# A change to a kernel

A Trainium2 kernel in Tile for eight cores. Each change is traced through the code before it is run; then its result is given, and at the end why.

## The inputs

From the reference program:

~~~python
kernel_name = 'mk_vit_tower_d1_tok_img256_r4_304ad4'
~~~

The reference program's inputs, by name, type and shape, before any split over the cores:

~~~text
x: bfloat16 [4, 64, 64, 64]
L0_tok_conv1_w: bfloat16 [16, 64]
L0_tok_conv1_b: bfloat16 [16]
L0_tok_bn_gamma: bfloat16 [16]
L0_tok_bn_beta: bfloat16 [16]
L0_tok_bn_mean: bfloat16 [16]
L0_tok_bn_var: bfloat16 [16]
L0_tok_conv2_w: bfloat16 [9, 16]
L0_tok_conv2_b: bfloat16 [9]
L0_attn_Wq: bfloat16 [64, 64]
L0_attn_bq: bfloat16 [64]
L0_attn_Wk: bfloat16 [64, 64]
L0_attn_bk: bfloat16 [64]
L0_attn_Wv: bfloat16 [64, 64]
L0_attn_bv: bfloat16 [64]
L0_ffn_router_w: bfloat16 [32, 64]
L0_ffn_router_b: bfloat16 [32]
L0_ffn_W1: bfloat16 [32, 64, 16]
L0_ffn_b1: bfloat16 [32, 16]
L0_ffn_W2: bfloat16 [32, 16, 64]
L0_ffn_b2: bfloat16 [32, 64]
~~~

## The kernel

This version passes the check below.

~~~python
import numpy as np
import ml_dtypes
import concourse.bass as bass
from concourse import mybir
from concourse.libnrt import (
    PhysicalAddress,
    get_dma_mask_from_physical,
    logical_to_physical_core_id,
)
BF = mybir.dt.bfloat16
F32 = mybir.dt.float32
I32 = mybir.dt.int32
AF = mybir.ActivationFunctionType
OP = mybir.AluOpType
AX = mybir.AxisListType.X
ET = mybir.EngineType
BIG = 1e30
S4_LIMIT = (56.0 / 8.0) ** 4
G0_LIMIT = 14.0 ** 2
EPS = 1e-5
NP = 30
LAG = 2
def input_shard_spec():
    return {"x": (("core_a", "core_b"), None, None, None)}
def _consts():
    p = np.arange(128)
    ident = (p[:, None] == p[None, :]).astype(np.float32)
    def shift(d):
        m = np.zeros((128, 128), np.float32)
        for a in range(128):
            b = a + d
            if 0 <= b < 128 and a // 64 == b // 64:
                m[a, b] = 1.0
        return m
    expand = np.zeros((128, 512), np.float32)
    for e in range(32):
        expand[64 + e, e * 16:(e + 1) * 16] = -BIG
        expand[96 + e, e * 16:(e + 1) * 16] = 1.0
    later = np.zeros((128, 512 + 128), np.float32)
    for e in range(32):
        later[96 + e, (e + 1) * 16:512] = -BIG
        later[96 + e, 512 + e] = 1.0
        later[96 + e, 512 + e + 1:544] = -BIG
        later[64 + e, 512 + e] = -BIG
    c = np.concatenate([ident, shift(-1), shift(1), expand, later], axis=1)
    return c.astype(ml_dtypes.bfloat16)
def kernel(tc, ins, outs):
    nc = tc.nc
    out = outs[0]
    x = ins["x"]
    cf_d = nc.inline_tensor(np.tile(np.eye(32, dtype=np.float32), (1, 4)), name="cf32")
    cb_d = nc.inline_tensor(_consts(), name="cbf")
    stage = nc.dram_tensor("stage", [16 * 8 * 2 * 4096], BF)
    pools = [
        tc.tile_pool(name="sb", bufs=1),
        tc.tile_pool(name="wk", bufs=2),
        tc.tile_pool(name="ps", bufs=2, space=bass.MemoryType.PSUM),
    ]
    sb, wk, ps = [p.__enter__() for p in pools]
    def T(name, shape, dt=BF):
        return sb.tile(shape, dt, name=name)
    xC = T("xC", [64, 64, 64])
    xB = T("xB", [128, 16, 64])
    c1T = T("c1T", [64, 32])
    w2s = T("w2s", [9, 17])
    bn = T("bn", [32, 5])
    rp = T("rp", [32, 128], F32)
    cb = T("cb", [128, 1536])
    wqk = T("wqk", [64, 2, 64])
    bq = T("bq", [64, 1])
    wv = T("wv", [128, 64])
    bvb = T("bvb", [128, 64])
    rwT = T("rwT", [64, 32])
    rbb = T("rbb", [128, 32])
    W1x = T("W1x", [128, 640])
    b1b = T("b1b", [128, 512])
    W2s = T("W2s", [128, 5, 64])
    eps = T("eps", [128, 1], F32)
    junk = T("junk", [128, 512])
    c2w = T("c2w", [9, 4, 32])
    wdT = T("wdT", [128, 9, 68])
    ones = T("ones", [128, 1], F32)
    dum = T("dum", [128, 1], F32)
    mhalf = T("mhalf", [128, 4], F32)
    nc.vector.memset(bn[:, 0:1], 1.0)
    nc.vector.memset(bn[:, 1:2], 0.0)
    nc.vector.memset(bn[:, 2:3], 1.0)
    nc.gpsimd.memset(bn[:, 3:5], 0.0)
    nc.gpsimd.memset(W2s[:, 4, :], 0.0)
    nc.vector.memset(c1T[:], 0.0)
    nc.vector.memset(eps[:], EPS)
    nc.vector.memset(junk[:], 0.0)
    def bnv(i):
        return bn[0:16, i:i + 1]
    def bsrc(k):
        return ins["L0_tok_" + k].rearrange("(o z) -> o z", z=1)
    xf = x[0]
    nc.sync.dma_start(xC[:, 0:32, :], xf[:, 0:32, :])
    nc.scalar.dma_start(xC[:, 32:64, :], xf[:, 32:64, :])
    nc.gpsimd.dma_start(rp[:], cf_d[:, :])
    nc.gpsimd.dma_start(bnv(3), bsrc("conv1_b"))
    nc.sync.dma_start(c1T[:, 0:16], ins["L0_tok_conv1_w"].rearrange("o c -> c o"))
    nc.scalar.dma_start(bnv(0), bsrc("bn_var"))
    nc.gpsimd.dma_start(bnv(4), bsrc("bn_mean"))
    nc.sync.dma_start(bnv(1), bsrc("bn_gamma"))
    nc.scalar.dma_start(w2s[:, 0:16], ins["L0_tok_conv2_w"][:, :])
    nc.gpsimd.dma_start(bnv(2), bsrc("bn_beta"))
    pid = nc.sync.partition_id()
    half = nc.sync.snap(pid % 2)
    for a in range(2):
        nc.sync.dma_start(
            xB[a * 64:(a + 1) * 64, :, :],
            xf[bass.ds(half * 32 + a * 16, 16), :, :].rearrange("t h w -> h t w"),
        )
    nc.scalar.dma_start(w2s[:, 16:17], ins["L0_tok_conv2_b"].rearrange("(k z) -> k z", z=1))
    nc.gpsimd.dma_start(cb[:, 0:384], cb_d[:, 0:384])
    nc.sync.dma_start(wqk[:, 0, :], ins["L0_attn_Wq"][:, :])
    nc.sync.dma_start(wqk[:, 1, :], ins["L0_attn_Wk"][:, :])
    nc.gpsimd.dma_start(bq[:], ins["L0_attn_bq"].rearrange("(o z) -> o z", z=1))
    for z in range(2):
        nc.gpsimd.dma_start(wv[64 * z:64 * z + 64, :], ins["L0_attn_Wv"][:, :])
    nc.sync.dma_start(bvb[:], ins["L0_attn_bv"].rearrange("(z k) -> z k", z=1).to_broadcast([128, 64]))
    nc.sync.dma_start(rwT[:], ins["L0_ffn_router_w"].rearrange("e d -> d e"))
    nc.sync.dma_start(rbb[:], ins["L0_ffn_router_b"].rearrange("(z k) -> z k", z=1).to_broadcast([128, 32]))
    nc.sync.dma_start(cb[64:128, 384:1536], cb_d[64:128, 384:1536])
    nc.sync.dma_start(W1x[0:64, 0:512].rearrange("d (e h) -> d e h", h=16), ins["L0_ffn_W1"].rearrange("e d h -> d e h"))
    nc.sync.dma_start(b1b[96:128, :], ins["L0_ffn_b1"].rearrange("(z e) h -> z (e h)", z=1).to_broadcast([32, 512]))
    nc.sync.dma_start(W2s[:, 0:4, :], ins["L0_ffn_W2"].rearrange("(j e) h d -> (e h) j d", j=4))
    nc.sync.dma_start(W2s[0:32, 4, :], ins["L0_ffn_b2"][:, :])
    ident = cb[:, 0:128]
    sh_m = {-1: cb[:, 128:256], 0: cb[:, 0:128], 1: cb[:, 256:384]}
    nc.scalar.activation(dum[:], eps[:], AF.Sqrt)
    nc.gpsimd.memset(mhalf[:], -0.5)
    nc.vector.memset(c2w[:], 0.0)
    nc.vector.memset(wdT[:], 0.0)
    nc.vector.memset(ones[:], 1.0)
    nc.gpsimd.memset(W1x[0:64, 512:640], 0.0)
    def warm(n):
        j_ps = ps.tile([128, 512], F32, name="j_ps", tag="m")
        for _ in range(n):
            nc.tensor.matmul(j_ps[:], junk[:, 0:128], junk[:], start=True, stop=True)
    manual = tc.manual_schedule(engines={ET.PE, ET.Activation, ET.DVE})
    manual.__enter__()
    warm(7)
    sd = T("sd", [32, 1], F32)
    nc.scalar.activation(sd[:], bn[:, 0:1], AF.Sqrt, bias=eps[0:32])
    dmn = T("dmn", [32, 1], F32)
    nc.vector.tensor_tensor(dmn[:], bn[:, 3:4], bn[:, 4:5], OP.subtract)
    sb2 = T("sb2", [32, 2], F32)
    nc.vector.reciprocal(sd[:], sd[:])
    nc.vector.tensor_tensor(sb2[:, 0:1], bn[:, 1:2], sd[:], OP.mult)
    nc.vector.scalar_tensor_tensor(sb2[:, 1:2], dmn[:], sb2[:, 0:1], bn[:, 2:3], OP.mult, OP.add)
    sbp = ps.tile([128, 2], F32, name="sbp", tag="m")
    nc.tensor.matmul(sbp[:], rp[:], sb2[:], start=True, stop=True)
    sbr = T("sbr", [128, 2], F32)
    nc.vector.tensor_copy(sbr[:], sbp[:])
    y_sb = T("y_sb", [128, 16, 2, 64])
    for hh in range(2):
        y_ps = ps.tile([128, 16, 32], F32, name="y_ps", tag="o")
        for g in range(4):
            nc.tensor.matmul(
                y_ps[32 * g:32 * g + 32].rearrange("p w h -> p (w h)"),
                c1T[:],
                xC[:, hh * 32:hh * 32 + 32, 16 * g:16 * g + 16].rearrange("c h w -> c w h"),
                start=True, stop=True, tile_position=(0, 32 * g),
            )
        nc.scalar.activation(
            y_sb[:, :, 0, hh * 32:hh * 32 + 32], y_ps[:],
            AF.Relu, bias=sbr[:, 1:2], scale=sbr[:, 0:1],
        )
        nc.vector.tensor_copy(y_sb[:, :, 1, hh * 32:hh * 32 + 32], y_sb[:, :, 0, hh * 32:hh * 32 + 32])
    nc.vector.tensor_copy(
        c2w[:, :, 0:17], w2s[:].rearrange("k (g o) -> k g o", g=1).to_broadcast([9, 4, 17]))
    w_ps = ps.tile([128, 16], BF, name="w_ps", tag="m")
    nc.tensor.transpose(w_ps[:, 0:9], c2w[:].rearrange("k g o -> k (g o)"), ident[0:9, 0:9])
    c2T = T("c2T", [128, 9])
    nc.vector.tensor_copy(c2T[:], w_ps[:, 0:9])
    wd_ps = [ps.tile([128, 2, 512], F32, name="wd_ps", tag="S") for _ in range(2)]
    for wl in range(16):
        for g in range(4):
            nc.tensor.matmul(
                wd_ps[g // 2][:, g % 2, wl * 9:wl * 9 + 9],
                y_sb[32 * g:32 * g + 17, wl, :, :].rearrange("p a h -> p (a h)"),
                c2T[32 * g:32 * g + 17, :],
                start=True, stop=True, tile_position=(32 * g, 0),
            )
    wdT4 = wdT[:].rearrange("p (i j) w -> p j i w", j=3)
    for gp in range(2):
        src = wd_ps[gp][:, :, 0:144].rearrange("p g (w i j) -> p j i g w", i=3, j=3)
        for j in range(3):
            s0 = 2 + 32 * gp + j - 1
            args = (wdT4[:, j, :, s0:s0 + 32].rearrange("p i (g w) -> p i g w", w=16), src[:, j])
            if (j + gp) % 2:
                nc.scalar.copy(*args)
            else:
                nc.vector.tensor_copy(*args)
    wdS = T("wdS", [128, 2, 204])
    for q, i in enumerate((0, 2)):
        sh_ps = ps.tile([128, 204], F32, name="sh_ps", tag="m")
        nc.tensor.matmul(sh_ps[:], sh_m[i - 1], wdT[:, 3 * i:3 * i + 3, :].rearrange("p a w -> p (a w)"), start=True, stop=True)
        nc.scalar.copy(wdS[:, q, :], sh_ps[:])
    def wslice(i, j):
        if i == 1:
            return wdT[:, 3 + j:4 + j, 2:66]
        return wdS[:, i // 2, j * 68 + 2:j * 68 + 66].rearrange("p (a w) -> p a w", a=1)
    wT = T("wT", [64, 2, 2, 64])
    AA = T("AA", [128, 128])
    AT = T("AT", [64, 64])
    g08 = T("g08", [128, 1], F32)
    nrm = T("nrm", [64, 2], F32)
    fli = T("fli", [1, 1], I32)
    def weights():
        tq = ps.tile([64, 2, 64], BF, name="tq", tag="m")
        for z in range(2):
            nc.tensor.transpose(tq[:, z, :], wqk[:, z, :], ident[0:64, 0:64])
        for z in range(2):
            nc.scalar.copy(wT[:, :, z, :], tq[:])
        wq2 = wT[:, 0, :, :].rearrange("p a d -> p (a d)")
        wk2 = wT[:, 1, :, :].rearrange("p a d -> p (a d)")
        a_ps = ps.tile([128, 260], F32, name="a_ps", tag="m")
        nc.tensor.matmul(a_ps[:, 0:128], wq2, wk2, start=True, stop=True)
        nc.tensor.matmul(a_ps[:, 192:193], wk2, bq[:], start=True, stop=True)
        nc.tensor.matmul(a_ps[0:64, 128:192], wT[:, 1, 0, :], wT[:, 0, 0, :], start=True, stop=True)
        nc.scalar.copy(AA[:], a_ps[:, 0:128])
        nc.scalar.activation(g08[:], a_ps[:, 192:193], AF.Copy, scale=0.125)
        nc.scalar.copy(AT[:], a_ps[0:64, 128:192])
        n_ps = ps.tile([64, 64], F32, name="n_ps", tag="m")
        nc.tensor.matmul(n_ps[:], AT[:], AT[:], start=True, stop=True)
        nsq = T("nsq", [64, 64], F32)
        nc.scalar.activation(nsq[:], n_ps[:], AF.Square, accum_out=nrm[:, 0:1])
        nc.scalar.activation(nrm[:, 1:2], g08[0:64], AF.Square, scale=8.0)
        f_ps = ps.tile([1, 2], F32, name="f_ps", tag="m")
        nc.tensor.matmul(f_ps[:], ones[0:64], nrm[:], start=True, stop=True)
        return f_ps
    def flags(f_ps):
        flf = T("flf", [1, 2], F32)
        nc.vector.tensor_scalar(flf[:, 0:1], f_ps[:, 0:1], S4_LIMIT, None, OP.is_gt)
        nc.vector.tensor_scalar(flf[:, 1:2], f_ps[:, 1:2], G0_LIMIT, None, OP.is_gt)
        nc.vector.tensor_tensor(fli[:], flf[:, 0:1], flf[:, 1:2], OP.max)
    xh = T("xh", [128, 16, 64])
    xr = T("xr", [128, 16, 64])
    cc_cm = tc.collective(
        replica_groups=[list(range(8))],
        shared_outs=[xr[:], stage[:]],
        sems=6,
    )
    cc = cc_cm.__enter__()
    def route(arm, r):
        node = arm.node_id_4 & 1
        base = arm.logical - arm.logical % 8
        ph = logical_to_physical_core_id(base + r, node, trn_type="TRN2")
        pa = PhysicalAddress.from_phys(ph)
        return pa, get_dma_mask_from_physical(arm.pa.phys, ph)
    def send(hf):
        sl = slice(hf * 8, hf * 8 + 8)
        for arm in tc.SwitchCoreId([ET.Pool], n=256):
            pa, mask = route(arm, (arm.logical % 8) ^ 1)
            cc.remote_dma(
                xr[:, sl, :], xh[:, sl, :], remote_sem=cc.sems[hf],
                pid=pa.pnc, routing_id=pa.rid, dma_engine_mask=mask,
            )
    def recv(hf):
        sl = slice(hf * 8, hf * 8 + 8)
        for arm in tc.SwitchCoreId([ET.Pool], n=256):
            pa, mask = route(arm, (arm.logical % 8) ^ 1)
            cc.wait_inc(cc.sems[hf], bin(mask).count("1"), acquire=[xr[:, sl, :]])
    CH = [(0, 4), (4, 4), (8, 4), (12, 4)]
    outv = out.rearrange("b (k a t h) w -> (b k a) t (h w)", k=2, a=2, t=16)
    y_all = T("y_all", [128, 16, 64])
    def gather(c):
        t0, nt = CH[c]
        tsl = slice(t0, t0 + nt)
        st = stage[t0 * 65536:(t0 + nt) * 65536].rearrange("(r a t h w) -> r a t h w", r=8, a=2, t=nt, w=64)
        for arm in tc.SwitchCoreId([ET.Pool, ET.SP], n=256):
            r = arm.logical % 8
            if r == 0:
                inc = 0
                for q in range(1, 8):
                    node = arm.node_id_4 & 1
                    base = arm.logical - arm.logical % 8
                    pq = logical_to_physical_core_id(base + q, node, trn_type="TRN2")
                    inc += bin(get_dma_mask_from_physical(pq, arm.pa.phys)).count("1")
                for a in range(2):
                    nc.sync.dma_start(
                        outv[a, tsl, :].rearrange("t (h w) -> h t w", w=64),
                        y_all[64 * a:64 * a + 64, tsl, :],
                    )
                cc.wait_inc(cc.sems[2 + c], inc, acquire=[stage[t0 * 65536:(t0 + nt) * 65536]])
                nc.sync.dma_start(
                    outv[2:16, tsl, :].rearrange("r t e -> r (t e)"),
                    st[1:8].rearrange("r a t h w -> (r a) (t h w)"),
                )
            else:
                pa, mask = route(arm, 0)
                cc.remote_dma(
                    st[r].rearrange("a t h w -> a h t w"),
                    y_all[:, tsl, :], remote_sem=cc.sems[2 + c],
                    pid=pa.pnc, routing_id=pa.rid, dma_engine_mask=mask,
                )
    hres = T("hres", [128, 16, 64], F32)
    xT = T("xT", [128, 16, 128])
    Va = T("Va", [128, 32, 65])
    G = T("G", [128, 16, 128])
    osb = T("osb", [128, 16, 65], F32)
    nc.gpsimd.memset(Va[:, :, 64:65], 1.0)
    nc.gpsimd.memset(osb[:], 0.0)
    def bc(ap, n, m=64):
        return ap.rearrange("p (t z) -> p t z", z=1).to_broadcast([128, n, m])
    def transposes(src, hf, base, act):
        k0 = base // 2 + 4 * hf
        tp = ps.tile([128, 4, 128], BF, name="tp", tag="m")
        for k in range(4):
            s = 8 * hf + 2 * k
            nc.tensor.transpose(tp[:, k, :], src[:, s:s + 2, :].rearrange("p t d -> p (t d)"), ident)
        if act:
            nc.scalar.copy(xT[:, k0:k0 + 2, :], tp[:, 0:2, :])
            nc.vector.tensor_copy(xT[:, k0 + 2:k0 + 4, :], tp[:, 2:4, :])
        else:
            nc.vector.tensor_copy(xT[:, k0:k0 + 4, :], tp[:])
    def values(hf, base):
        k0 = base // 2 + 4 * hf
        vp = [ps.tile([128, 4, 64], F32, name="vp", tag="m") for _ in range(2)]
        for k in range(4):
            for r in range(2):
                rs = slice(64 * r, 64 * r + 64)
                nc.tensor.matmul(vp[r][:, k, :], xT[rs, k0 + k, :], wv[rs, :], start=True, stop=True, tile_position=(64 * r, 0))
        Vv = Va[:, 2 * k0:2 * k0 + 8, 0:64].rearrange("p (k r) d -> p r k d", r=2)
        for r in range(2):
            nc.vector.tensor_tensor(
                Vv[:, r], vp[r][:],
                bvb[:].rearrange("p (a d) -> p a d", a=1).to_broadcast([128, 4, 64]), OP.add)
    def queries(hf, c, act):
        gp = [ps.tile([128, 2, 128], F32, name="gp", tag="m") for _ in range(2)]
        t0 = 8 * hf + 4 * c
        Gv = G[:, t0:t0 + 4, :].rearrange("p (k r) q -> p r k q", r=2)
        k0 = t0 // 2
        for r in range(2):
            rs = slice(64 * r, 64 * r + 64)
            nc.tensor.matmul(
                gp[r][:].rearrange("p k q -> p (k q)"), AA[rs, :],
                xT[rs, k0:k0 + 2, :].rearrange("p k q -> p (k q)"), start=True, stop=True, tile_position=(64 * r, 0))
        for r in range(2):
            args = (Gv[:, r], gp[r][:])
            if act and r == 0:
                nc.scalar.activation(*args, AF.Identity, bias=g08[:], scale=0.125)
            else:
                nc.vector.tensor_scalar(*args, 0.125, g08[:], OP.mult, OP.add)
    ORDER = [(1, 1), (1, 0), (0, 1), (0, 0), (2, 1), (2, 0), (1, 2), (0, 2), (2, 2)]
    POOL = ((1, 2), (2, 2))
    def products(hf, which, prs):
        t0 = hf * 8
        for i, j in ORDER:
            if ((i, j) in POOL) != which:
                continue
            pr = prs[(i, j)] = wk.tile([128, 8, 64], BF, name="pr", bufs=18)
            eng = nc.gpsimd if which else nc.vector
            eng.tensor_tensor(pr[:], xB[:, t0:t0 + 8, :], wslice(i, j).to_broadcast([128, 8, 64]), OP.mult)
            yield
    def accumulate(prs):
        h_ps = ps.tile([128, 8, 64], F32, name="h_ps", tag="o")
        for n, (i, j) in enumerate(ORDER):
            lo, hi = (0, 64) if j == 1 else ((0, 63) if j == 0 else (1, 64))
            ol = lo - (j - 1)
            nc.tensor.matmul(
                h_ps[:, :, ol:ol + hi - lo], sh_m[1 - i], prs[(i, j)][:, :, lo:hi],
                start=(n == 0), stop=(n == 8), skip_group_check=True,
            )
        return h_ps
    def centre(h_ps, n):
        nmu = wk.tile([128, n], F32, name="nmu")
        nc.vector.tensor_reduce(nmu[:], h_ps, AX, OP.add)
        nc.vector.tensor_scalar(nmu[:], nmu[:], -1.0 / 64, None, OP.mult)
        xc = wk.tile([128, n, 64], BF, name="xc")
        nc.vector.tensor_tensor(xc[:], h_ps, bc(nmu[:], n), OP.add)
        return xc
    P = {}
    o_t = {}
    def qk(c, u):
        t0, nt = CH[c]
        m = 4 // nt
        s = ps.tile([128, 2, 512], F32, name="s", tag="S")
        for k in range(m):
            for r in range(2):
                rs = slice(64 * r, 64 * r + 64)
                nc.tensor.matmul(
                    s[:, r, k * 512 // m:(k + 1) * 512 // m], xT[rs, u * m + k, :],
                    G[rs, t0:t0 + nt, :].rearrange("p t q -> p (t q)"), start=True, stop=True, tile_position=(64 * r, 0))
        p = wk.tile([128, 2, 512], BF, name="p", bufs=NP)
        nc.scalar.activation(p[:], s[:], AF.Exp)
        P[(c, u)] = p
    def pv(c, u):
        t0, nt = CH[c]
        m = 4 // nt
        if u == 0:
            o_t[c] = [ps.tile([128, nt, 65], F32, name="o_ps", tag="o") for _ in range(2)]
        p = P.pop((c, u))
        for k in range(m):
            for z in range(2):
                for t in range(nt):
                    for r in range(2):
                        rs = slice(64 * r, 64 * r + 64)
                        q0 = (k * nt + t) * 128
                        nc.tensor.matmul(
                            o_t[c][r][:, t, :], p[rs, z, q0:q0 + 128], Va[rs, 2 * (u * m + k) + z, :],
                            start=(u == 0 and k == 0 and z == 0 and t == 0), stop=(u * m + k == 15 and z == 1),
                            tile_position=(64 * r, 0), skip_group_check=True)
    def bias1():
        nc.gpsimd.tensor_copy(W1x[64:96, 0:512], cb[64:96, 384:896])
        nc.gpsimd.tensor_copy(W1x[64:128, 512:640], cb[64:128, 1408:1536])
        nc.gpsimd.tensor_tensor(W1x[96:128, 0:512], b1b[96:128, :], cb[96:128, 384:896], OP.mult)
        nc.gpsimd.tensor_tensor(W1x[96:128, 0:512], W1x[96:128, 0:512], cb[96:128, 896:1408], OP.add)
    def ffn(c, last):
        t0, nt = CH[c]
        tsl = slice(t0, t0 + nt)
        o = osb[:, tsl, :]
        for r in range(2):
            nc.vector.tensor_tensor(o, o, o_t[c][r][:], OP.add)
        li = wk.tile([128, nt], F32, name="li")
        nc.vector.reciprocal(li[:], o[:, :, 64])
        h2 = wk.tile([128, nt, 64], F32, name="h2")
        nmu = wk.tile([128, nt], F32, name="nmu2")
        for t in range(nt):
            nc.vector.scalar_tensor_tensor(
                h2[:, t, :], o[:, t, 0:64], li[:, t:t + 1], hres[:, t0 + t, :], OP.mult, OP.add, accum_out=nmu[:, t:t + 1])
        nc.vector.tensor_scalar(nmu[:], nmu[:], -1.0 / 64, None, OP.mult)
        xc = wk.tile([128, nt, 64], BF, name="xc2")
        nc.vector.tensor_tensor(xc[:], h2[:], bc(nmu[:], nt), OP.add)
        sq = wk.tile([128, nt, 64], F32, name="sq2")
        var = wk.tile([128, nt], F32, name="var2")
        std = wk.tile([128, nt], F32, name="std")
        rs = wk.tile([128, nt], F32, name="rs2")
        if not last:
            yield
        X2 = wk.tile([128, nt, 128], BF, name="X2")
        tp = ps.tile([64, nt, 128], BF, name="tp2", tag="m")
        for t in range(nt):
            nc.tensor.transpose(tp[:, t, :], xc[:, t, :], ident)
        if last:
            nc.scalar.activation(sq[:], xc[:], AF.Square)
            nc.vector.tensor_reduce(var[:], sq[:], AX, OP.add)
            nc.scalar.copy(X2[0:64], tp[:])
            nc.scalar.activation(std[:], var[:], AF.Sqrt, bias=eps[:], scale=1.0 / 64)
        else:
            nc.gpsimd.tensor_tensor(sq[:], xc[:], xc[:], OP.mult)
            nc.vector.tensor_copy(X2[0:64], tp[:])
            yield
            nc.vector.tensor_reduce(var[:], sq[:], AX, OP.add)
            nc.gpsimd.tensor_scalar(var[:], var[:], 1.0 / 64, EPS, OP.mult, OP.add)
            nc.gpsimd.tensor_tensor(rs[:], var[:], mhalf[:, 0:nt], OP.pow)
            yield
            yield
            nc.vector.tensor_tensor(std[:], var[:], rs[:], OP.mult)
        lg = wk.tile([128, nt, 32], F32, name="lg")
        nc.vector.tensor_tensor(
            lg[:], rbb[:].rearrange("p (t z) -> p t z", t=1).to_broadcast([128, nt, 32]), bc(std[:], nt, 32), OP.mult)
        lp = ps.tile([128, nt, 32], F32, name="lp", tag="m")
        for t in range(nt):
            nc.tensor.matmul(lp[:, t, :], X2[0:64, t, :], rwT[:], start=True, stop=True)
        nc.vector.tensor_tensor(lg[:], lp[:], lg[:], OP.add)
        if last:
            nc.vector.reciprocal(rs[:], std[:])
        mx = wk.tile([128, nt], F32, name="mxl")
        nc.vector.tensor_reduce(mx[:], lg[:], AX, OP.max)
        oh = wk.tile([128, nt, 2, 32], BF, name="oh")
        nc.vector.tensor_tensor(oh[:, :, 0, :], lg[:], bc(mx[:], nt, 32), OP.is_lt)
        for t in range(nt):
            nc.vector.tensor_scalar(oh[:, t, 1, :], lg[:, t, :], mx[:, t:t + 1], std[:, t:t + 1], OP.is_ge, OP.mult)
        if not last:
            yield
            yield
        tpo = ps.tile([64, nt, 128], BF, name="tpo", tag="m")
        for t in range(nt):
            nc.tensor.transpose(tpo[:, t, :], oh[:, t, :, :].rearrange("p a e -> p (a e)"), ident)
        if last:
            hn = nt // 2
            nc.scalar.copy(X2[64:128, 0:hn], tpo[:, 0:hn])
            nc.vector.tensor_copy(X2[64:128, hn:nt], tpo[:, hn:nt])
        else:
            nc.vector.tensor_copy(X2[64:128], tpo[:])
        hid = wk.tile([128, 5, nt * 128], BF, name="hid")
        for j in range(5):
            if not last:
                yield
            hp = ps.tile([128, nt * 128], F32, name="hp", tag="m")
            nc.tensor.matmul(hp[:], W1x[:, j * 128:(j + 1) * 128], X2[:].rearrange("p t q -> p (t q)"), start=True, stop=True)
            if last and j % 2 == 0:
                nc.scalar.activation(hid[:, j, :], hp[:], AF.Relu)
            else:
                nc.vector.tensor_scalar(hid[:, j, :], hp[:], 0.0, None, OP.max)
        if not last:
            yield
            yield
        op = ps.tile([128, nt, 64], F32, name="op", tag="m")
        for t in range(nt):
            for j in range(5):
                nc.tensor.matmul(op[:, t, :], hid[:, j, t * 128:(t + 1) * 128], W2s[:, j, :], start=(j == 0), stop=(j == 4), skip_group_check=True)
        if not last:
            yield
        yo = wk.tile([128, nt, 64], F32, name="yo")
        for t in range(nt):
            nc.vector.scalar_tensor_tensor(yo[:, t, :], op[:, t, :], rs[:, t:t + 1], h2[:, t, :], OP.mult, OP.add)
        nc.vector.tensor_tensor(y_all[:, tsl, :], yo[:], h2[:], OP.max)
        gather(c)
    pr0, pr1 = {}, {}
    for _ in products(0, True, pr0):
        pass
    for _ in products(1, True, pr1):
        pass
    for _ in products(0, False, pr0):
        pass
    f_ps = weights()
    warm(1)
    p1 = products(1, False, pr1)
    h0 = accumulate(pr0)
    next(p1)
    xc = centre(h0[:], 8)
    sq = wk.tile([128, 8, 64], F32, name="sq")
    nc.scalar.activation(sq[:], xc[:], AF.Square)
    next(p1)
    var = wk.tile([128, 8], F32, name="var")
    nc.vector.tensor_reduce(var[:], sq[:], AX, OP.add)
    nc.scalar.activation(var[:], var[:], AF.Sqrt, bias=eps[:], scale=1.0 / 64)
    nc.scalar.activation(dum[:], eps[:], AF.Exp)
    nc.vector.reciprocal(var[:], var[:])
    nc.vector.tensor_tensor(xh[:, 0:8, :], xc[:], bc(var[:], 8), OP.mult)
    send(0)
    transposes(xh, 0, 0, True)
    queries(0, 0, True)
    queries(0, 1, True)
    nc.scalar.copy(hres[:, 0:8, :], h0[:])
    def head1():
        for _ in p1:
            pass
        h1 = accumulate(pr1)
        yield
        xc = centre(h1[:], 8)
        nc.vector.tensor_copy(hres[:, 8:16, :], h1[:])
        sq = wk.tile([128, 8, 64], F32, name="sq")
        nc.gpsimd.tensor_tensor(sq[:], xc[:], xc[:], OP.mult)
        var = wk.tile([128, 8], F32, name="var")
        rs = wk.tile([128, 8], F32, name="rs")
        nc.vector.tensor_reduce(var[:], sq[:], AX, OP.add)
        for z in range(2):
            zs = slice(4 * z, 4 * z + 4)
            nc.gpsimd.tensor_scalar(var[:, zs], var[:, zs], 1.0 / 64, EPS, OP.mult, OP.add)
            nc.gpsimd.tensor_tensor(rs[:, zs], var[:, zs], mhalf[:], OP.pow)
            nc.vector.tensor_tensor(xh[:, 8 + 4 * z:12 + 4 * z, :], xc[:, zs, :], bc(rs[:, zs], 4), OP.mult)
        send(1)
        for _ in range(5):
            yield
        transposes(xh, 1, 0, False)
        yield
        queries(1, 0, False)
        queries(1, 1, False)
        flags(f_ps)
    def partner(hf):
        recv(hf)
        transposes(xr, hf, 16, False)
        yield
        values(hf, 16)
        yield
    side = []
    def run_side():
        for g in list(side):
            try:
                next(g)
            except StopIteration:
                side.remove(g)
    def nun(c):
        return 4 * CH[c][1]
    pend = [(c, u) for c in range(len(CH)) for u in range(nun(c))]
    born = {}
    def slot(n, c, u, npv):
        qk(c, u)
        born[(c, u)] = n
        for _ in range(npv):
            if pend and born.get(pend[0], n) <= n - LAG:
                drain()
    def drain():
        f = pend.pop(0)
        pv(*f)
        if f[1] == nun(f[0]) - 1:
            side.append(ffn(f[0], f[0] == len(CH) - 1))
    seq = [(0, k) for k in range(4)] + [(1, k) for k in range(4)]
    seq += [(0, k) for k in range(4, 8)] + [(1, k) for k in range(4, 8)]
    seq += [(0, k) for k in range(8, 16)] + [(1, k) for k in range(8, 16)]
    seq += [(c, u) for c in range(2, len(CH)) for u in range(nun(c))]
    side.append(head1())
    for n, (c, u) in enumerate(seq):
        slot(n, c, u, 0 if n < 12 else 2)
        if n == 7:
            while side:
                run_side()
            values(0, 0)
            values(1, 0)
            bias1()
        if n == 10:
            side.append(partner(0))
        if n == 12:
            side.append(partner(1))
        run_side()
    nc.scalar.activation(dum[:], eps[:], AF.Sqrt)
    while pend:
        drain()
    while side:
        run_side()
    manual.__exit__(None, None, None)
    cc_cm.__exit__(None, None, None)
    for p in reversed(pools):
        p.__exit__(None, None, None)
~~~

## The check

Each version is built for the chip and then run in the instruction-level simulator with its race detector on. The run must end, and the outputs must be finite and agree with the reference within bounds. A version can fail by a data race, a semaphore race, a deadlock, NaN or inf, wrong values, a read of memory that it has not written, or a refusal by the build. The simulator fills memory that was never written with NaN and refuses most reads of bytes that still belong to an earlier tile. Tile gives a tile its slot at its first write; tiles of one tag take their slots in the order in which the code first writes them, while other ready work may be reordered; a deadlock over slots is found when the kernel is built.

## Change 1, to the kernel above

~~~diff
--- before.py
+++ after.py
@@ -231,7 +231,9 @@
         nc.scalar.activation(nrm[:, 1:2], g08[0:64], AF.Square, scale=8.0)
         f_ps = ps.tile([1, 2], F32, name="f_ps", tag="m")
         nc.tensor.matmul(f_ps[:], ones[0:64], nrm[:], start=True, stop=True)
-        return f_ps
+        f_sb = T("f_sb", [1, 2], F32)
+        nc.scalar.copy(f_sb[:], f_ps[:])
+        return f_sb
     def flags(f_ps):
         flf = T("flf", [1, 2], F32)
         nc.vector.tensor_scalar(flf[:, 0:1], f_ps[:, 0:1], S4_LIMIT, None, OP.is_gt)
@@ -242,7 +244,7 @@
     cc_cm = tc.collective(
         replica_groups=[list(range(8))],
         shared_outs=[xr[:], stage[:]],
-        sems=6,
+        sems=7,
     )
     cc = cc_cm.__enter__()
     def route(arm, r):
@@ -264,7 +266,7 @@
         for arm in tc.SwitchCoreId([ET.Pool], n=256):
             pa, mask = route(arm, (arm.logical % 8) ^ 1)
             cc.wait_inc(cc.sems[hf], bin(mask).count("1"), acquire=[xr[:, sl, :]])
-    CH = [(0, 4), (4, 4), (8, 4), (12, 4)]
+    CH = [(0, 4), (4, 4), (8, 4), (12, 2), (14, 2)]
     outv = out.rearrange("b (k a t h) w -> (b k a) t (h w)", k=2, a=2, t=16)
     y_all = T("y_all", [128, 16, 64])
     def gather(c):
@@ -306,17 +308,6 @@
     nc.gpsimd.memset(osb[:], 0.0)
     def bc(ap, n, m=64):
         return ap.rearrange("p (t z) -> p t z", z=1).to_broadcast([128, n, m])
-    def transposes(src, hf, base, act):
-        k0 = base // 2 + 4 * hf
-        tp = ps.tile([128, 4, 128], BF, name="tp", tag="m")
-        for k in range(4):
-            s = 8 * hf + 2 * k
-            nc.tensor.transpose(tp[:, k, :], src[:, s:s + 2, :].rearrange("p t d -> p (t d)"), ident)
-        if act:
-            nc.scalar.copy(xT[:, k0:k0 + 2, :], tp[:, 0:2, :])
-            nc.vector.tensor_copy(xT[:, k0 + 2:k0 + 4, :], tp[:, 2:4, :])
-        else:
-            nc.vector.tensor_copy(xT[:, k0:k0 + 4, :], tp[:])
     def values(hf, base):
         k0 = base // 2 + 4 * hf
         vp = [ps.tile([128, 4, 64], F32, name="vp", tag="m") for _ in range(2)]
@@ -358,6 +349,10 @@
             yield
     def accumulate(prs):
         h_ps = ps.tile([128, 8, 64], F32, name="h_ps", tag="o")
+        for _ in accumulate_steps(prs, h_ps):
+            pass
+        return h_ps
+    def accumulate_steps(prs, h_ps):
         for n, (i, j) in enumerate(ORDER):
             lo, hi = (0, 64) if j == 1 else ((0, 63) if j == 0 else (1, 64))
             ol = lo - (j - 1)
@@ -365,7 +360,7 @@
                 h_ps[:, :, ol:ol + hi - lo], sh_m[1 - i], prs[(i, j)][:, :, lo:hi],
                 start=(n == 0), stop=(n == 8), skip_group_check=True,
             )
-        return h_ps
+            yield
     def centre(h_ps, n):
         nmu = wk.tile([128, n], F32, name="nmu")
         nc.vector.tensor_reduce(nmu[:], h_ps, AX, OP.add)
@@ -388,10 +383,10 @@
         p = wk.tile([128, 2, 512], BF, name="p", bufs=NP)
         nc.scalar.activation(p[:], s[:], AF.Exp)
         P[(c, u)] = p
-    def pv(c, u):
+    def pv(c, u, start, stop):
         t0, nt = CH[c]
         m = 4 // nt
-        if u == 0:
+        if start:
             o_t[c] = [ps.tile([128, nt, 65], F32, name="o_ps", tag="o") for _ in range(2)]
         p = P.pop((c, u))
         for k in range(m):
@@ -402,19 +397,22 @@
                         q0 = (k * nt + t) * 128
                         nc.tensor.matmul(
                             o_t[c][r][:, t, :], p[rs, z, q0:q0 + 128], Va[rs, 2 * (u * m + k) + z, :],
-                            start=(u == 0 and k == 0 and z == 0 and t == 0), stop=(u * m + k == 15 and z == 1),
+                            start=(start and k == 0 and z == 0 and t == 0), stop=(stop and k == m - 1 and z == 1),
                             tile_position=(64 * r, 0), skip_group_check=True)
     def bias1():
         nc.gpsimd.tensor_copy(W1x[64:96, 0:512], cb[64:96, 384:896])
         nc.gpsimd.tensor_copy(W1x[64:128, 512:640], cb[64:128, 1408:1536])
         nc.gpsimd.tensor_tensor(W1x[96:128, 0:512], b1b[96:128, :], cb[96:128, 384:896], OP.mult)
         nc.gpsimd.tensor_tensor(W1x[96:128, 0:512], W1x[96:128, 0:512], cb[96:128, 896:1408], OP.add)
+    def collect(c):
+        t0, nt = CH[c]
+        o = osb[:, t0:t0 + nt, :]
+        for r in range(2):
+            nc.vector.tensor_tensor(o, o, o_t[c][r][:], OP.add)
     def ffn(c, last):
         t0, nt = CH[c]
         tsl = slice(t0, t0 + nt)
         o = osb[:, tsl, :]
-        for r in range(2):
-            nc.vector.tensor_tensor(o, o, o_t[c][r][:], OP.add)
         li = wk.tile([128, nt], F32, name="li")
         nc.vector.reciprocal(li[:], o[:, :, 64])
         h2 = wk.tile([128, nt, 64], F32, name="h2")
@@ -430,6 +428,7 @@
         std = wk.tile([128, nt], F32, name="std")
         rs = wk.tile([128, nt], F32, name="rs2")
         if not last:
+            yield
             yield
         X2 = wk.tile([128, nt, 128], BF, name="X2")
         tp = ps.tile([64, nt, 128], BF, name="tp2", tag="m")
@@ -481,7 +480,10 @@
         for j in range(5):
             if not last:
                 yield
-            hp = ps.tile([128, nt * 128], F32, name="hp", tag="m")
+            if last:
+                hp = ps.tile([128, nt * 128], F32, name="hpl", tag="S")
+            else:
+                hp = ps.tile([128, nt * 128], F32, name="hp", tag="m")
             nc.tensor.matmul(hp[:], W1x[:, j * 128:(j + 1) * 128], X2[:].rearrange("p t q -> p (t q)"), start=True, stop=True)
             if last and j % 2 == 0:
                 nc.scalar.activation(hid[:, j, :], hp[:], AF.Relu)
@@ -508,38 +510,67 @@
         pass
     for _ in products(0, False, pr0):
         pass
-    f_ps = weights()
-    warm(1)
     p1 = products(1, False, pr1)
     h0 = accumulate(pr0)
+    warm(2)
+    f_ps = weights()
+    warm(6)
     next(p1)
-    xc = centre(h0[:], 8)
-    sq = wk.tile([128, 8, 64], F32, name="sq")
-    nc.scalar.activation(sq[:], xc[:], AF.Square)
-    next(p1)
-    var = wk.tile([128, 8], F32, name="var")
-    nc.vector.tensor_reduce(var[:], sq[:], AX, OP.add)
-    nc.scalar.activation(var[:], var[:], AF.Sqrt, bias=eps[:], scale=1.0 / 64)
+    sums = T("sums", [128, 2, 4], F32)
+    var0 = T("var0", [128, 2, 4], F32)
+    xc0 = T("xc0", [128, 2, 4, 64])
+    sq0 = T("sq0", [128, 2, 4, 64], F32)
+    for z in range(2):
+        nc.vector.tensor_reduce(sums[:, z], h0[:, 4 * z:4 * z + 4, :], AX, OP.add)
+    for z in range(2):
+        nc.vector.tensor_scalar(sums[:, z], sums[:, z], -1.0 / 64, None, OP.mult)
+    for z in range(2):
+        nc.vector.tensor_tensor(xc0[:, z], h0[:, 4 * z:4 * z + 4, :], bc(sums[:, z], 4), OP.add)
+        nc.scalar.activation(sq0[:, z], xc0[:, z], AF.Square)
+    for z in range(2):
+        nc.vector.tensor_reduce(var0[:, z], sq0[:, z], AX, OP.add)
+        nc.scalar.activation(var0[:, z], var0[:, z], AF.Sqrt, bias=eps[:], scale=1.0 / 64)
     nc.scalar.activation(dum[:], eps[:], AF.Exp)
-    nc.vector.reciprocal(var[:], var[:])
-    nc.vector.tensor_tensor(xh[:, 0:8, :], xc[:], bc(var[:], 8), OP.mult)
+    for z in range(2):
+        nc.vector.reciprocal(var0[:, z], var0[:, z])
+        nc.vector.tensor_tensor(xh[:, 4 * z:4 * z + 4, :], xc0[:, z], bc(var0[:, z], 4), OP.mult)
     send(0)
-    transposes(xh, 0, 0, True)
+    def keys(src, t0, base, act):
+        k0 = (base + t0) // 2
+        tp = ps.tile([128, 2, 128], BF, name="tp", tag="m")
+        for k in range(2):
+            nc.tensor.transpose(tp[:, k, :], src[:, t0 + 2 * k:t0 + 2 * k + 2, :].rearrange("p t d -> p (t d)"), ident)
+        if act:
+            nc.scalar.copy(xT[:, k0:k0 + 2, :], tp[:])
+        else:
+            nc.vector.tensor_copy(xT[:, k0:k0 + 2, :], tp[:])
+    keys(xh, 0, 0, False)
     queries(0, 0, True)
-    queries(0, 1, True)
-    nc.scalar.copy(hres[:, 0:8, :], h0[:])
+    keys(xh, 4, 0, True)
     def head1():
+        queries(0, 1, False)
+        next(p1)
+        yield
+        nc.vector.tensor_copy(hres[:, 0:8, :], h0[:])
         for _ in p1:
             pass
-        h1 = accumulate(pr1)
+        yield
+        values(0, 0)
+        yield
+        h1 = ps.tile([128, 8, 64], F32, name="h_ps", tag="o")
+        acc = accumulate_steps(pr1, h1)
+        for n in range(3):
+            for _ in range(3):
+                next(acc)
+            yield
         yield
         xc = centre(h1[:], 8)
-        nc.vector.tensor_copy(hres[:, 8:16, :], h1[:])
-        sq = wk.tile([128, 8, 64], F32, name="sq")
-        nc.gpsimd.tensor_tensor(sq[:], xc[:], xc[:], OP.mult)
+        sq = wk.tile([128, 8, 64], BF, name="sq")
+        nc.vector.tensor_tensor(sq[:], xc[:], xc[:], OP.mult)
         var = wk.tile([128, 8], F32, name="var")
         rs = wk.tile([128, 8], F32, name="rs")
         nc.vector.tensor_reduce(var[:], sq[:], AX, OP.add)
+        nc.vector.tensor_copy(hres[:, 8:16, :], h1[:])
         for z in range(2):
             zs = slice(4 * z, 4 * z + 4)
             nc.gpsimd.tensor_scalar(var[:, zs], var[:, zs], 1.0 / 64, EPS, OP.mult, OP.add)
@@ -548,17 +579,21 @@
         send(1)
         for _ in range(5):
             yield
-        transposes(xh, 1, 0, False)
+        for t0 in (8, 12):
+            keys(xh, t0, 0, False)
+            yield
+        values(1, 0)
         yield
         queries(1, 0, False)
+        yield
         queries(1, 1, False)
         flags(f_ps)
     def partner(hf):
         recv(hf)
-        transposes(xr, hf, 16, False)
-        yield
+        for t0 in (0, 4):
+            keys(xr, 8 * hf + t0, 16, False)
+            yield
         values(hf, 16)
-        yield
     side = []
     def run_side():
         for g in list(side):
@@ -569,39 +604,47 @@
     def nun(c):
         return 4 * CH[c][1]
     pend = [(c, u) for c in range(len(CH)) for u in range(nun(c))]
+    order = [(0, k) for k in range(4)] + [(1, k) for k in range(4)]
+    order += [(c, k) for c in (0, 1) for k in range(8, 12)]
+    order += [(0, k) for k in range(4, 8)] + [(0, k) for k in range(12, 16)]
+    rest1 = [(1, k) for k in range(4, 8)] + [(1, k) for k in range(12, 16)]
+    rest2 = [(2, k) for k in range(16)]
+    for a, b in zip(rest1, rest2):
+        order += [a, b]
+    order += rest2[8:] + [(c, u) for c in (3, 4) for u in range(nun(c))]
+    pvs = sorted(order, key=lambda f: f[0])
+    first = {}
+    lastu = {}
+    for f in pvs:
+        first.setdefault(f[0], f)
+        lastu[f[0]] = f
+    pend = list(pvs)
     born = {}
-    def slot(n, c, u, npv):
+    hold = [0]
+    def drain(n):
+        f = pend.pop(0)
+        pv(*f, f == first[f[0]], f == lastu[f[0]])
+        if f == lastu[f[0]]:
+            collect(f[0])
+            side.append(ffn(f[0], f[0] == len(CH) - 1))
+            hold[0] = n + 2
+    side.append(head1())
+    for n, (c, u) in enumerate(order):
         qk(c, u)
         born[(c, u)] = n
-        for _ in range(npv):
-            if pend and born.get(pend[0], n) <= n - LAG:
-                drain()
-    def drain():
-        f = pend.pop(0)
-        pv(*f)
-        if f[1] == nun(f[0]) - 1:
-            side.append(ffn(f[0], f[0] == len(CH) - 1))
-    seq = [(0, k) for k in range(4)] + [(1, k) for k in range(4)]
-    seq += [(0, k) for k in range(4, 8)] + [(1, k) for k in range(4, 8)]
-    seq += [(0, k) for k in range(8, 16)] + [(1, k) for k in range(8, 16)]
-    seq += [(c, u) for c in range(2, len(CH)) for u in range(nun(c))]
-    side.append(head1())
-    for n, (c, u) in enumerate(seq):
-        slot(n, c, u, 0 if n < 12 else 2)
-        if n == 7:
-            while side:
-                run_side()
-            values(0, 0)
-            values(1, 0)
-            bias1()
-        if n == 10:
+        for _ in range(0 if n < 12 else 2):
+            if pend and n >= hold[0] and born.get(pend[0], n) <= n - LAG:
+                drain(n)
+        if n == 4:
             side.append(partner(0))
         if n == 12:
+            bias1()
+        if n == 16:
             side.append(partner(1))
         run_side()
     nc.scalar.activation(dum[:], eps[:], AF.Sqrt)
     while pend:
-        drain()
+        drain(0)
     while side:
         run_side()
     manual.__exit__(None, None, None)
~~~

### Trace

1. Hunks in order.
- `weights`: adds `f_sb` (SBUF), an ACT copy of `f_ps`, and returns `f_sb`.
- `sems` goes from 6 to 7.
- `CH` gains a fifth entry: the last four columns become (12,2) and (14,2).
- `transposes` is removed; later `keys` takes its place, with half-size `tp` (tag m).
- `accumulate` is split into a generator.
- `pv` takes `start`/`stop`; `collect` is taken out of `ffn`.
- `ffn`: one more yield, and `hpl` under tag S when last.
- Head: accumulation comes before `weights`, with new tiles `sums`, `var0`, `xc0`, `sq0`.
- `head1` and `partner` are re-cut; `sq` becomes bf16 on DVE.
- Main loop: new `order`, `pvs`, `hold`, and new points for `partner` and `bias1`.

2. `f_sb`. The copy is ACT PSUM to SBUF, [1,2], which is legal. `flags` on DVE reads `f_sb` after that write. The m slot that `f_ps` used to hold until `flags` is now freed at the copy.

3. Semaphores and stage. `gather` uses `cc.sems[2 + c]` with c=0..4, so 2..6; seven exist. For c=3 the slice is 12*65536 to 14*65536, or 131072 elements = 8*2*2*64*64. c=4 ends at 16*65536 = 1048576 = 16*8*2*4096, the size of `stage`. Slices are disjoint and each semaphore has one wait.

4. Order of `qk`. n=0-3: (0,0-3); 4-7: (1,0-3); 8-11: (0,8-11); 12-15: (1,8-11); 16-19: (0,4-7); 20-23: (0,12-15); 24-39: (1,4-7),(1,12-15) alternating with (2,0-7); 40-47: (2,8-15); 48-55: c=3; 56-63: c=4. That is 64 in all, and each pair occurs once.

5. Are `xT` and `G` written before each `qk` reads them? PE follows program order, so a late write would be a read of unwritten bytes. Before the loop: `xT` 0:4 and `G` 0:4. `head1` at n=0 runs `queries(0, 1, False)`, giving `G` 4:8, first needed at n=4. `partner(0)` joins at n=4: `xT` 8:10 at n=4, 10:12 at n=5, needed from n=8.
`head1` goes on: n=1 `hres` and products, n=2 `values(0,0)`, n=3-5 three matmuls each, n=6 empty, n=7 centre through `send(1)`. Its five yields end n=7..11. Then n=12 writes `xT` 4:6, n=13 6:8, n=14 `values(1,0)`, n=15 `G` 8:12, n=16 `G` 12:16. (0,4) comes at n=16, (0,6) at n=18, (2,0) at n=25, c=3 at n=48. `partner(1)` at n=16-17 writes `xT` 12:16, needed at n=20. All precede their readers.

6. `Va` for `pv`. `pvs` for c=0 runs 0-3, 8-11, 4-7, 12-15. Drains: n=12-15 two each, covering u=0-3 and 8-11; their `Va` 0:8 (n=2) and 16:24 (n=6) exist. (0,4) was born at 16 and drains at n=18, with `Va` 8:16 from n=14. (0,12) drains at n=22, with `Va` 24:32 from n=18. (0,15) drains at n=25. Column 64 comes from the early memset.

7. Accumulation bits. For c=0 `start` is (0,0) and `stop` (0,15), which is also last in the reordered list. The first matmul clears the whole 2 KiB bank and later `t` columns overwrite, as the PSUM page of the Trainium skill says of bits cleared by `first_mm`. `o_t[c][0]` and `[1]` are separate tiles, so the two row tiles write different banks. For nt=2, m=2: `s[:, r, k*256:(k+1)*256]` matches `q0 = (k*nt+t)*128`; key indices u*2+k reach 15. The second `start=True` in a bank of `s` clears only bits; the values of k=0 stay.

8. Tag o, two slots. `h0` is last read at n=1 (`hres`), `h1` at n=7; `o_t[0]` is first written at n=12. `collect(0)` at n=25 is emitted before any (1,0) matmul, since `hold` is 27. c=1 ends at n=40, c=2 at 49, c=3 at 57; each `collect` comes before the next chunk's first write. No slot cycle.

9. Tag m, two slots. `values` interleaves two live tiles, so no other m tile may stay live. At n=2, 6, 14, 18 none does: `f_ps` is gone, `tp` is read in its own step, and no `ffn` has begun. `op` lives across one yield. `ffn` takes 16 steps: chunk 0 n=25-40, chunk 1 n=40-55, chunk 2 from n=49, chunk 3 from n=57. Chunk 1's `op` is written at n=54, where chunk 2 needs just `lp`, one at a time; n=55 frees `op` first. Chunk 2's `op` at n=63 is freed first in the next pass.

10. Could three `ffn`s overrun the two-slot wk tags? After the loop `side` is chunks 2, 3, 4. The first pass finishes chunk 2, takes chunk 3 to step 8, then runs chunk 4 whole. Live at most: two. Chunk 4's `hid` is first written before chunk 3's, and both find slots released by chunks 1 and 2. `hpl` in tag S follows the last `s`, whose exp has been emitted; 1 KiB fits a two-bank slot.

11. `p` slots: 30. Outstanding peaks at 13 at n=12, before drains, and stays below that afterwards. `pr`: 9+9=18 of 18.

12. Pool order across cores. `recv(0)` at n=4 now comes before `send(1)` at n=7. Does any core wait for what its partner sends after its own wait? `recv(0)` needs only the partner's `send(0)`, issued before the loop. `recv(1)` at n=16 follows both `send(1)`s. `gather(4)` now comes before `gather(3)` on every core alike; core 0 waits on separate semaphores and no sender waits for core 0 there. No cycle.

13. Head arithmetic. Each half z reduces 4 columns, scales by -1/64, adds, squares, reduces, takes sqrt with eps and the reciprocal; `xh` 0:4 and 4:8 are both written before `send(0)`. `g08` and `AA` come from `weights`, earlier than `queries(0, 0, True)`. `sq` in bf16 rounds each square; its sum goes to fp32, and 64 rounded terms shift the variance far less than the bf16 of `xh`. The nine `next(acc)` calls emit all nine matmuls.

14. `bias1` at n=12 writes `W1x` rows 64-127; the first `hp` is n=33 or so. New SBUF tiles add about 3 KiB, with well over 50 KiB free.

15. Weighing: no fault found. The riskiest new access is `qk(0, 4)` at n=16 on `xT` 4, closed by `keys(xh, t0, 0, False)` at n=12; next the interleaved `values`, closed by the freed `f_ps`. The forecast is a pass, with residual doubt over builder scheduling of the Pool blocks.

Verdict before the run: it passes the check (chance of passing: 85 in 100).

### Result

The version passed the check.

## Why change 1 passed

A near version deadlocked:

~~~text
concourse.bass_interp.DeadlockException: Deadlock detected!
Tile vp_699 (needed by I-701, InstMatmult from kernel.py::315) is waiting for a slot of tag 'm' of pool 'ps' (bufs=2); all of that tag's slots are held by f_ps_361, vp_698.
If the tiles on a line above must be live at the same time, raise bufs= for their tag or give some of them another tag.
Core 0, ins I-702, InstMatmult from kernel.py::315 deadlocked waiting for instruction I-701, InstMatmult from kernel.py::315 to start in instruction I-702
Core 0, ins I-703, InstMatmult from kernel.py::315 deadlocked waiting for instruction I-702, InstMatmult from kernel.py::315 to start in instruction I-703
[cut]
~~~

From that version to this one:

~~~diff
--- before.py
+++ after.py
@@ -232,5 +232,7 @@
         f_ps = ps.tile([1, 2], F32, name="f_ps", tag="m")
         nc.tensor.matmul(f_ps[:], ones[0:64], nrm[:], start=True, stop=True)
-        return f_ps
+        f_sb = T("f_sb", [1, 2], F32)
+        nc.scalar.copy(f_sb[:], f_ps[:])
+        return f_sb
     def flags(f_ps):
         flf = T("flf", [1, 2], F32)
~~~

Tag `m` of pool `ps` has `bufs=2`, and the place nearest to breaking is `values`, whose list `vp = [ps.tile(...) for _ in range(2)]` needs two `m` slots at once, because its matmuls alternate between `vp[0]` and `vp[1]` before either is read.

In the near version `weights` returned the PSUM tile `f_ps` itself, and `flags(f_ps)`, its last reader, is the final call of `head1`. The re-cut `head1` calls `values(0, 0)` at n=2 and `values(1, 0)` at n=14, both ahead of `flags` on the program's order. So at the first `values` one slot was still held by `f_ps`, the first `vp` took the other, and the second `vp` could get none: the message says exactly that the slots "are held by f_ps_361, vp_698" while `vp_699` waits. The reader that would free `f_ps` comes later in the manually ordered stream, so the wait never ends.

Here `nc.scalar.copy(f_sb[:], f_ps[:])` is the last reader of `f_ps`, inside `weights`; `flags` reads SBUF. In the kernel before the change, `while side: run_side()` finished `head1`, with `flags`, before any `values`. The slot rule is stated by the message and the check.

On a chip. No chip run of this version is shown, and a pass in the simulator leaves that open.

The trace in hindsight. The forecast was right. Steps 2 and 9 decided it: the copy frees the slot, and `values` needs both.

Step 10 holds. Chunk 3's `ffn` joins at n=57 and has taken seven steps by n=63; the first pass after the loop takes its eighth, which stops at the `yield` before the first write of `hid`. Chunk 2 took 15 of its 16 steps from n=49 to n=63, so the same pass finishes it and then runs chunk 4, which passes no `yield`, whole.

Step 9's "16 steps" is right too: a chunk that is not the last passes 15 yields. Step 14's "well over 50 KiB free" holds only if the 16 KiB of DMA scratch counts as free: the tiles take about 159 KiB per partition, which leaves about 49 KiB of the roughly 208 KiB usable.

To carry over. When a change moves work that needs every slot of a PSUM tag ahead of the last read of an older tile of that tag, find that last read in program order and check that it comes before the new allocation.
